# A change to a kernel

A Trainium2 kernel in raw Bass. Each change is traced through the code before it is run; then its result is given, and at the end why.

## The inputs

The reference program's inputs, by name, type and shape:

~~~text
L0_attn_x: float32 [1, 1024, 256]
L0_attn_Wq: float32 [256, 256]
L0_attn_bq: float32 [256]
L0_attn_Wk: float32 [256, 256]
L0_attn_bk: float32 [256]
L0_attn_Wv: float32 [256, 256]
L0_attn_bv: float32 [256]
L0_attn_Wo: float32 [256, 256]
L0_attn_bo: float32 [256]
L0_ffn_gate_w: float32 [16, 256]
L0_ffn_gate_b: float32 [16]
L0_ffn_w1: float32 [16, 176, 256]
L0_ffn_b1: float32 [16, 176]
L0_ffn_w2: float32 [16, 256, 176]
L0_ffn_b2: float32 [16, 256]
L0_ffn_w3: float32 [16, 176, 256]
L0_ffn_b3: float32 [16, 176]
L0_ffn_ws1: float32 [352, 256]
L0_ffn_bs1: float32 [352]
L0_ffn_ws2: float32 [256, 352]
L0_ffn_bs2: float32 [256]
L0_ffn_ws3: float32 [352, 256]
L0_ffn_bs3: float32 [352]
L1_attn_W_qkv: float32 [256, 3072]
L1_attn_W_out: float32 [2048, 256]
L1_attn_s: float32 [1, 8, 4]
L1_ffn_ln1_w: float32 [256]
L1_ffn_ln2_w: float32 [256]
L1_ffn_Wq: float32 [256, 256]
L1_ffn_Wk: float32 [256, 256]
L1_ffn_Wv: float32 [256, 256]
L1_ffn_Wo: float32 [256, 256]
L1_ffn_A: float32 [256, 16]
L1_ffn_B: float32 [16, 1024]
L1_ffn_W_in_base: float32 [1024, 256]
L1_ffn_W_up_base: float32 [1024, 256]
L1_ffn_W_down: float32 [256, 1024]
L2_attn_Wq: float32 [2048, 256]
L2_attn_Wk: float32 [2048, 256]
L2_attn_Wv: float32 [2048, 256]
L2_attn_Wg: float32 [2048, 256]
L2_attn_Wo: float32 [256, 2048]
L2_attn_Ws1: float32 [16, 256]
L2_attn_Ws2: float32 [1024, 16]
L2_attn_bs2: float32 [1024]
L2_attn_g_norm_weight: float32 [128]
L2_ffn_gate: float32 [256, 32]
L2_ffn_gate_up_proj: float32 [32, 256, 192]
L2_ffn_down_proj: float32 [32, 96, 256]
L3_attn_Wq: float32 [256, 256]
L3_attn_Wv: float32 [256, 256]
L3_attn_Wg: float32 [256, 256]
L3_attn_Wo: float32 [256, 256]
L3_attn_beta: float32 [16]
L3_attn_ln_g: float32 [256]
L3_attn_ln_b: float32 [256]
L3_ffn_gate_weight: float32 [16, 256]
L3_ffn_expert_bias: float32 [16]
L3_ffn_gate_proj: float32 [16, 128, 256]
L3_ffn_up_proj: float32 [16, 128, 256]
L3_ffn_down_proj: float32 [16, 256, 128]
L3_ffn_shared_gate: float32 [128, 256]
L3_ffn_shared_up: float32 [128, 256]
L3_ffn_shared_down: float32 [256, 128]
~~~

## The kernel

This version passes the check below. Parts that the changes do not touch are left out, as marked.

~~~python
import numpy as np
import concourse.bass as bass
from concourse import mybir
from contextlib import ExitStack
F32 = mybir.dt.float32
F32R = mybir.dt.float32r
BF16 = mybir.dt.bfloat16
ALU = mybir.AluOpType
ACT = mybir.ActivationFunctionType
AX = mybir.AxisListType
P = 128
T = 1024
# ... lines 13 to 15 left out
NH = T // HALF
TB = T // P
# ... lines 18 to 228 left out
def moe(nc, core, name, w_dram, n_chunks, n_ahead, kind=None, E=16, top_k=0, gate_w=None, bias_row=None, sel_w=None,
# ... lines 230 to 233 left out
    first = shared if routed else n_chunks
    with ExitStack() as ctx:
# ... lines 236 to 333 left out
        def plain(c):
            return not routed or (isinstance(c, int) and c < first)
# ... lines 336 to 361 left out
        def _(pe):
# ... lines 363 to 372 left out
            def down(k, slot, h):
                pe.wait_ge(hl_ready, k + 1)
                begin = isinstance(k, int) and k < 2
                for m in range(DC):
                    c0 = DN + m * P
                    for n, (w, x) in enumerate(((wh, hh), (wl, hh), (wh, hl))):
                        mm = pe.matmul(acc[m][h][:, :], w[:, slot, c0:c0 + P], x[:, h, :], start=begin and n == 0,
                                       stop=False, skip_group_check=True)
                mm.then_inc(y_done, 1)
            def gate_up(c, slot, h):
# ... lines 383 to 385 left out
                if routed and isinstance(c, int) and c == first + 1:
# ... lines 387 to 391 left out
            def spread_weights(c):
# ... lines 393 to 404 left out
                if b2_dram is not None:
                    pe.wait_ge(b2_split, 2)
                    for m in range(DC):
                        for h in range(NH):
                            for w in (b2h, b2l):
                                pe.matmul(acc[m][h][:, :], w[:, m * P:(m + 1) * P], cwr[:, half(h)], start=False,
                                          stop=False, skip_group_check=True)
            def products(c, i, slot):
                pe.wait_ge(w_split, c * 3 + 3)
                at_weights = routed and isinstance(c, int) and c == first
                after_weights = routed and isinstance(c, int) and c == first + 1
# ... lines 416 to 428 left out
        def _(act):
# ... lines 430 to 442 left out
            def high(c, h):
# ... lines 444 to 446 left out
                else:
                    act.wait_ge(h_ready, k - 2 * first + 1)
# ... lines 449 to 460 left out
            def rows(c, i, slot):
                act.wait_ge(w_split, c * 3 + 3)
                if routed and isinstance(c, int) and c == first:
# ... lines 464 to 474 left out
        def _(dve):
# ... lines 476 to 550 left out
            def times_weight(c, h):
                k = c * 2 + h
                dve.wait_ge(t_ready, k + 1)
                if isinstance(c, int) and c == first:
# ... lines 555 to 562 left out
            def rows(c, i, slot):
                if routed and isinstance(c, int) and c == first:
# ... lines 565 to 574 left out
                for h in range(NH):
# ... lines 576 to 580 left out
                    if routed and isinstance(c, int) and c == 0 and h == 1 and first > 1:
                        weigh()
                    low(c, h)
                if routed and isinstance(c, int) and c == 0 and first == 1:
                    weigh()
            if routed:
                scores()
                if not first:
# ... lines 589 to 597 left out
def gemm3(pe, out, wh, wl, xh, xl, first=True, last=True):
    n, total = 0, 3 * len(wh)
    for k in range(len(wh)):
        for w, x in ((wh[k], xh[k]), (wl[k], xh[k]), (wh[k], xl[k])):
            mm = pe.matmul(out, w, x, start=first and n == 0, stop=last and n == total - 1)
            n += 1
    return mm
def decay_attention(nc, core, w_dram, cols_dram, before):
    with ExitStack() as outer:
# ... lines 607 to 614 left out
        with ExitStack() as ctx:
# ... lines 616 to 624 left out
            def first_loads(sp):
                for j, (part, dram) in enumerate(srcs):
# ... lines 627 to 782 left out
        before(sync=first_loads, gpsimd=first_splits)
# ... lines 784 to 941 left out
def attend_causal(nc, core, name, qk, v, scale, masks_dram, before, sync, gpsimd):
# ... lines 943 to 946 left out
    NP = 12
    SLOTS = 3
    PLACES = ((0, 2), (1,), (0, 1), (2,))
    steps = [(w, kb) for w, (Q, h) in enumerate(UNITS) for kb in range(KEYS_OF[h])]
    visits = [(w, qb, s) for w, (Q, h) in enumerate(UNITS) for qb in range(4 * h, 4 * h + 4) for s in range(h + 1)]
    LAST_VISIT = [max(x for x, vi in enumerate(visits) if vi[0] == w) for w in range(len(UNITS))]
    LAST_STEP = [max(x for x, st in enumerate(steps) if st[0] == w) for w in range(len(UNITS))]
    def visits_by(g):
        return min(len(visits), (6, 7, 8, 10, 12, 14, 16)[g] if g < 7 else g + 10)
    after = [[] for _ in range(len(steps) + 6)]
# ... lines 957 to 970 left out
    for Q in range(2, QUADS):
        x = min(x for x, vi in enumerate(visits) if UNITS[vi[0]][0] == Q)
        first = min(g for g in range(len(steps)) if ("A", x) in after[g])
        for i in range(4):
            after[first - 3 + min(i, 2)].append(("P", 2 * Q + i // 2, i % 2))
    placed = [e for e in head if e[0] == "P"] + [e for es in after for e in es if e[0] == "P"]
    after = [[e for k in ("A", "MP", "DR") for e in es if e[0] in k] for es in after]
# ... lines 978 to 982 left out
    use = {e: u for u, e in enumerate(uses)}
    def width(g):
        w, kb = steps[g]
        h = UNITS[w][1]
        c0 = max(0, (kb - 4 * h) * P)
        return c0, HALF - c0, kb >= 4 * h
    with ExitStack() as ctx:
# ... lines 990 to 1021 left out
        def constants(pool):
# ... lines 1023 to 1025 left out
            for kind, places in enumerate(PLACES):
# ... lines 1027 to 1037 left out
        before(constants, sync=masks_in, gpsimd=masks, scalar=first_high, vector=first_low)
# ... lines 1039 to 1041 left out
        prob = sb("prob", [P, NP, HALF])
# ... lines 1043 to 1083 left out
        def _(pe):
# ... lines 1085 to 1126 left out
            def max_rows(w):
                wait_spare(pe, ("M", w))
                pe.wait_ge(m_steps, w + 1)
                ps = spare(("M", w))
                for i in range(8):
                    mm = pe.matmul(ps[:, i // 4, (i % 4) * P:(i % 4 + 1) * P], mpos[:, w % 2, i, :], nident[:, :],
                                   start=True, stop=True)
                mm.then_inc(a_ready, 1)
            def scores(g, p):
                w, kb = steps[g]
                Q, h = UNITS[w]
                c0, n, diag = width(g)
                if kb == 0 and p == 0:
# ... lines 1140 to 1143 left out
                for u in range(2):
                    t = 4 * g + 2 * p + u
                    rows = slice(64 * u, 64 * u + K)
                    mm = pe.matmul(core.bank[2 + t % 3][:, 0:n], kt[rows, 2 * (Q % SLOTS) + p, kb * P:(kb + 1) * P],
# ... lines 1148 to 1158 left out
            def values(g):
                w, kb = steps[g]
                Q, h = UNITS[w]
                c0, n, diag = width(g)
                if kb == 0 and w:
                    pe.wait_ge(ou_done, w)
                pe.wait_ge(p_ready, 4 * g + 4)
                for b in range(4):
                    mm = pe.matmul(core.bank[5][32 * b:32 * b + 32, c0:HALF], v[:, kb, 4 * Q + b, :],
                                   prob[:, (4 * g + b) % NP, 0:n], start=kb == 0, stop=kb == KEYS_OF[h] - 1,
                                   skip_group_check=True, tile_position=(0, 32 * b))
# ... lines 1170 to 1185 left out
            def others(events):
                for kind, x, *c in events:
                    if kind == "A":
                        maxima(x)
                    elif kind == "M":
                        max_rows(x)
# ... lines 1192 to 1210 left out
        def _(act):
# ... lines 1212 to 1228 left out
            for g in range(len(steps) + 6):
                if g < len(steps):
                    c0, n, diag = width(g)
                    for b in range(4):
                        t = 4 * g + b
                        if t >= NP:
                            act.wait_ge(av_done, (t - NP) // 4 + 1)
                        act.wait_ge(s_ready, t + 1)
                        act.activation(prob[:, t % NP, 0:n], core.bank[2 + t % 3][:, 0:n], ACT.Exp,
                                       scale=scale).then_inc(p_ready, 1)
                if 8 <= g < 10:
                    high(act, g - 6)
                for e in after[g]:
                    if e[0] == "P":
                        rounding(e[1], e[2])
                for w in range(len(UNITS)):
                    if LAST_STEP[w] + 1 == g:
                        act.wait_ge(av_done, g)
                        if w >= 2:
                            act.wait_ge(on_done, w - 1)
                        act.activation(ou[:, w % 2, :], core.bank[5][:, :], ACT.Copy).then_inc(ou_done, 1)
                    if LAST_STEP[w] + 4 == g:
                        act.wait_ge(r_steps, 2 * w + 2)
                        act.activation(rx[:, :, :, :], den[:, :, :].unsqueeze(3).to_broadcast([P, 4, 4, 32]),
                                       ACT.Copy).then_inc(rx_done, 1)
        @block.vector
        def _(dve):
            def maxima(x):
                w = visits[x][0]
                h = UNITS[w][1]
                qb, s, n, diag = seg(x)
                for p in range(2):
                    dve.wait_ge(a_ready, use["A", x, p] + 1)
                    dve.tensor_reduce(mseg[:, w % 2, 2 * p:2 * p + 2, qb % 4, s], spare(("A", x, p))[:, :, 0:n], AX.X,
                                      ALU.max).then_inc(a_read, 1)
                if LAST_VISIT[w] == x:
                    dve.wait_ge(a_read, 2 * x + 2)
                    if w >= 2:
                        dve.wait_ge(m_added, w - 1)
                    out = mpos[:, w % 2, :, 48:P:64].rearrange("p (a b) u -> p a u b", a=2)
                    got = mseg[:, w % 2, :, :, :].rearrange("p (a u) b s -> p a u b s", a=2)
                    for p in range(2):
                        step = dve.tensor_tensor(out[:, p], got[:, p, :, :, 0], got[:, p, :, :, h], ALU.max)
                    step.then_inc(m_steps, 1)
            def add_maxima(w):
                Q, h = UNITS[w]
                dve.wait_ge(a_ready, use["M", w] + 1)
                rows = qt[:, 2 * (Q % SLOTS):2 * (Q % SLOTS) + 2, half(h)]
                dve.tensor_tensor(rows, rows.bitcast(F32), spare(("M", w))[:, :, :], ALU.add).then_inc(m_added, 1)
            def invert(w):
                dve.wait_ge(a_ready, use["D", w] + 1)
                if w:
                    dve.wait_ge(rx_done, w)
                got = spare(("D", w))[:, 0, 16:HALF:32].rearrange("p (b a) -> p b a", b=4)
                dve.tensor_copy(den[:, :, :], got).then_inc(r_steps, 1)
                dve.wait_ge(r_steps, 2 * w + 1)
                dve.reciprocal(den[:, :, :], den[:, :, :]).then_inc(r_steps, 1)
            def scale_products(w):
                Q, h = UNITS[w]
                dve.wait_ge(a_ready, use["R", w] + 1)
                dve.wait_ge(ou_done, w + 1)
                dve.tensor_tensor(qk[:, Q, half(h)], ou[:, w % 2, :], spare(("R", w))[:, 0, :],
                                  ALU.mult).then_inc(on_done, 1)
            for kind, x, *_ in head:
                if kind == "A":
                    maxima(x)
                elif kind == "M":
                    add_maxima(x)
            for g in range(len(steps) + 6):
                for kind, x in [e for e in after[g] if e[0] in "AM"] + [e for e in after[g] if e[0] in "DR"]:
                    if kind == "A":
                        maxima(x)
                    elif kind == "M":
                        add_maxima(x)
                    elif kind == "D":
                        invert(x)
                    elif kind == "R":
                        scale_products(x)
            dve.wait_ge(on_done, len(UNITS))
def attend_window(nc, core, name, qk, k_dram, v, scale, groups, spread_dram, masks_dram, sink, before, sync, gpsimd):
# ... lines 1309 to 1315 stand in the diff
    BANDED = [(0, 0), (1, 0), (2, 0), (3, 0), (5, 1), (6, 1), (7, 1), (4, 0), (4, 1)]
    SEGS = [(OPEN[0], BANDED[0]), (BANDED[7],), (OPEN[1], BANDED[1]), (BANDED[8],)]
    SEGS += [(OPEN[x], BANDED[x]) for x in range(2, 7)]
    SEGS = [y for x in SEGS for y in x]
    GROUPS = [(0, 1), (2,), (3, 4), (5,), (6, 7), (8, 9), (10, 11), (12, 13), (14, 15)]
    HEAD = ((0, 1), (3, 4), (6, 7), (8, 9))
    LATE = (((2,), (5,), (10, 11)), ((12, 13), (14, 15)))
    FIRST = [k for g in HEAD for k in g] + [k for gs in LATE for g in gs for k in g]
    MW = 2 * P
    BAND = P + 64
# ... lines 1326 to 1332 stand in the diff
        return max(kb * P, h * HALF), min(kb * P + BAND, (h + 1) * HALF)
    def closed(i):
        lo, hi = band(*TILES[i])
        return lo < hi
    CLOSED = [i for i in range(len(TILES)) if closed(i)]
    order = [("A", 0, k) for g in HEAD for k in g] + [("M", 0)]
    for n in range(BATCHES + 1):
        for j in range(len(TILES) // 2):
            if n == 0 and j < 2:
                order += [("A", 0, k) for g in LATE[j] for k in g]
            if n == 0 and j == 2:
                order.append(("N", 0))
            if n + 1 < BATCHES:
                if j == 7:
                    order.append(("M", n + 1))
                order += [("A", n + 1, k) for g in groups_at(n, j) for k in g]
            if 0 < n and j in (1, 2, 4):
                order.append(({1: "D", 2: "T", 4: "R"}[j], n - 1))
    use = {key: u for u, key in enumerate(order)}
    def tile(n, i, a):
        return n * ROWS + i * PER + a
# ... lines 1354 to 1363 stand in the diff
        c_in, kn_in, prep, keys_out = sem("c_in"), sem("kn_in"), sem("prep"), sem("keys_out")
        band_closed = sem("band_closed")
        k0_in, k1_ones = (sem("k0_in0"), sem("k0_in1")), sem("k1_ones")
        q_in = [sem("q_in0"), sem("q_in1")]
        q_hi, q_lo, kn_steps, k1_act, k1_dve = sem("q_hi"), sem("q_lo"), sem("kn_steps"), sem("k1_act"), sem("k1_dve")
        a_ready, a_read, m_steps, m_rows, sinks = sem("a_ready"), sem("a_read"), sem("m_steps"), sem("m_rows"), sem("sinks")
        s_ready, p_ready, av_done, sum_done = sem("s_ready"), sem("p_ready"), sem("av_done"), sem("sum_done")
        ou_done, on_done, den_copied, r_steps, rx_done = sem("ou"), sem("on"), sem("den_copied"), sem("r_steps"), sem("rx")
        spread = sb("spread", [P, TB])
        open_ = sb("open", [P, BAND])
        mk_rows = sb("mk_rows", [P, 3 * P + 64], BF16)
        nident = sb("nident", [P, P])
        mpos = sb("mpos", [P, PER, 64], F32R)
        sk = sb("sk", [P, BATCHES * PER])
        sk8 = sb("sk8", [P, BATCHES * PER])
        st_q = sb("st_q", [P, PER, T])
        kn = sb("kn", [P, 2, PER, T], F32R)
        stage = sb("stage", [P, 2, HALF])
        mk_raw = stage[:, 0, 0:2 * MW].rearrange("p (u m) -> p u m", u=2)
        mk_rows_raw = stage[:, 1, 0:3 * P + 64]
        def load_queries(sp, n, a):
            for r in range(4):
                r0 = 64 * (r % 2) + 32 * a
                sp.dma_start(st_q[32 * r:32 * r + 32, a, :], qk[r0:r0 + 32, n, :]).then_inc(q_in[a], 16)
        def first_in(sp, written):
            sp.dma_start(mk_raw[:, :, :], masks_dram[:, 0:2 * MW].rearrange("p (u m) -> p u m", u=2)).then_inc(c_in, 16)
            sp.dma_start(mk_rows_raw, masks_dram[:, 2 * MW:2 * MW + 3 * P + 64]).then_inc(c_in, 16)
            sp.dma_start(spread[:, :], spread_dram).then_inc(c_in, 16)
            sp.dma_start(sk[:, :], sink.partition_broadcast(P)).then_inc(c_in, 16)
            written(sp, 0)
            for a in range(PER):
                load_queries(sp, 0, a)
            written(sp, NQ)
            for a in range(PER):
                for r in range(4):
                    r0 = 64 * (r % 2) + 32 * a
                    sp.dma_start(core.xn[32 * r:32 * r + 32, a, :], qk[r0:r0 + 32, NQ, :]).then_inc(k0_in[a], 16)
            for G in range(1, groups):
                written(sp, NQ + G)
                sp.dma_start(k_dram[G], qk[:, NQ + G, :]).then_inc(keys_out, 16)
        def constants(pool, written):
            pool.wait_ge(c_in, 64)
            pool.tensor_scalar(open_[:, :], mk_raw[:, 0, 0:BAND], 1e30, None, ALU.add).then_inc(prep, 1)
            pool.tensor_scalar(mk_rows[:, :], mk_rows_raw, 1.0, None, ALU.mult).then_inc(prep, 1)
            pool.memset(mpos[:, :, :].bitcast(F32), 0.0).then_inc(prep, 1)
            pool.tensor_scalar(sk8[:, :], sk[:, :], 1.0 / scale, None, ALU.mult).then_inc(prep, 1)
            pool.tensor_scalar(nident[:, :], core.ident[:, :], -1.0, None, ALU.mult).then_inc(prep, 1)
        def first_keys(dve, written):
            for a in range(PER):
                dve.wait_ge(k0_in[a], 64)
                dst, st = kn[:, 0, a, :], core.xn[:, a, :]
                dve.tensor_copy(dst, st).then_inc(kn_steps, 1)
                dve.wait_ge(kn_steps, 2 * a + 1)
                dve.tensor_tensor(dst[MR[a]], st[MR[a]], dst[MR[a]].bitcast(F32), ALU.subtract).then_inc(kn_steps, 1)
        before(sync=first_in, gpsimd=constants, vector=first_keys)
        mseg = sb("mseg", [P, PER, TB, NH])
        mrow = sb("mrow", [P, PER, TB])
        esink = sb("esink", [P, 2, PER, TB])
        den = sb("den", [P, TB, PER])
        dsum = sb("dsum", [P, HALF])
        prob = sb("prob", [P, 10, HALF])
        ql = sb("ql", [P, 2, PER, T], F32R)
        k1 = sb("k1", [P, PER, T], F32R)
        QA = (core.xh, core.xl)
        st_k = qk[:, NQ + 3, :]
        slot_of = [stage[:, x, :] for x in range(2)] + [prob[:, x, :] for x in range(10)] + [qk[:, NQ + 2, half(x)] for x in range(2)]
        sum_of = [qk[:, NQ, :], qk[:, NQ + 1, :], core.xn[:, 0, :]]
        sum_of = [m.rearrange("p (a q) -> p a q", a=PER) for m in sum_of]
        rx = core.xn[:, 1, :].rearrange("p (t a d) -> p t a d", t=TB, a=PER)
        ones = core.ones_r[:, 0:32].bitcast(F32)
        ring = (core.pair[0], core.pair[3])
        block = ctx.enter_context(nc.Block())
        def spare(key):
            return ring[use[key] % 2]
        def reads(n, k):
            return n * len(SEGS) + (k if n else FIRST.index(k)) + 1
        def rows_of(n, kind="M"):
            return PER * (n + (n > 0 or kind == "N"))
        def steps_of(n, kind="M"):
            return 2 * (n + (n > 0 or kind == "N"))
        def wait_spare(pe, key):
            u = use[key] - 2
            if u < 0:
                return
            kind, n = order[u][0], order[u][1]
            if kind == "A":
                pe.wait_ge(a_read, reads(n, order[u][2]))
            elif kind in "MN":
                pe.wait_ge(m_rows, rows_of(n, kind) + PER)
            elif kind == "D":
                pe.wait_ge(den_copied, n + 1)
            elif kind == "T":
                pe.wait_ge(r_steps, 2 * n + 1)
            else:
                pe.wait_ge(on_done, n + 1)
        def wait_weights(eng, n, i, a):
            eng.wait_ge(p_ready, tile(n, i, a) + 1)
            if closed(i):
                eng.wait_ge(band_closed, (n * len(CLOSED) + CLOSED.index(i)) * PER + a + 1)
        def queries_low(eng, n, a):
            eng.wait_ge(q_hi, PER * (n + 1) + a + 1 if n else PER * NH)
            eng.tensor_tensor(ql[HI[a], n % 2, a, :], st_q[HI[a], a, :], QA[n % 2][HI[a], a, :].bitcast(F32),
                              ALU.subtract).then_inc(q_lo, 1)
        @block.sync
        def _(sp):
            def keys(G, a):
                sp.wait_ge(kn_steps, G * 4 + 2 * a)
                if G == 1 and not a:
                    sp.wait_ge(keys_out, 16 * (groups - 1))
                for r in range(4):
                    r0 = 64 * (r % 2) + 32 * a
                    sp.dma_start(st_k[32 * r:32 * r + 32], k_dram[G, r0:r0 + 32, :]).then_inc(kn_in, 16)
            def queries(n):
                for a in range(PER):
                    sp.wait_ge(q_lo, (n - 1) * PER + a + 1)
                    load_queries(sp, n, a)
            queries(1)
            for n in range(BATCHES):
                G = n // 4 + 1
                if n % 4 in (1, 2) and G < groups:
                    keys(G, n % 4 - 1)
                if n + 2 < BATCHES:
                    queries(n + 2)
            sp.wait_ge(kn_steps, 4 * groups)
            sync(sp)
        @block.gpsimd
        def _(pool):
            for a in range(PER):
                one = core.ones_r[MR[a], 0:1].bitcast(F32).to_broadcast([64, T])
                pool.tensor_tensor(k1[MR[a], a, :], one, one, ALU.mult).then_inc(k1_ones, 1)
# ... lines 1494 to 1512 stand in the diff
            pool.wait_ge(s_ready, ROWS * (BATCHES - 1))
            gpsimd(pool)
        @block.tensor
        def _(pe):
            def maxima(n, k):
                qb, s = SEGS[k]
                G = n // 4
                if n == 0:
                    pe.wait_ge(q_hi, PER * (1 + qb // 4))
                elif k == 0:
                    pe.wait_ge(q_hi, PER * (n + 2))
                    if n % 4 == 0:
                        pe.wait_ge(kn_steps, G * 4 + 4)
                wait_spare(pe, ("A", n, k))
                ps = spare(("A", n, k))
                lo, hi = masked(k)
                for a in range(PER):
                    mm = pe.matmul(ps[:, a, :], QA[n % 2][HI[a], a, qb * P:(qb + 1) * P],
                                   kn[HI[a], G % 2, a, half(s)], start=True, stop=lo >= hi, tile_position=(64 * a, 0))
                if lo >= hi:
                    mm.then_inc(a_ready, 1)
            def masked(k):
                qb, s = SEGS[k]
                return max((qb + 1) * P - BAND, s * HALF), min((qb + 1) * P, (s + 1) * HALF)
            def mask_maxima(n, k):
                qb, s = SEGS[k]
                lo, hi = masked(k)
                if lo >= hi:
                    return
                ps = spare(("A", n, k))
                for c in range((lo - (qb + 1) * P + BAND) // 64, 3):
                    c0 = (qb + 1) * P - BAND + 64 * c
                    if c0 >= hi:
                        continue
                    for a in range(PER):
                        mm = pe.matmul(ps[:, a, c0 - s * HALF:c0 - s * HALF + 64], mk_rows[HI[a], c * P:(c + 1) * P],
                                       mk_rows[HI[a], 3 * P:3 * P + 64], start=False, stop=c0 + 64 == hi,
                                       tile_position=(64 * a, 0))
                mm.then_inc(a_ready, 1)
            def max_rows(n, kind="M"):
                wait_spare(pe, (kind, n))
                pe.wait_ge(m_steps, steps_of(n, kind) + 2)
                ps = spare((kind, n))
                for a in range(PER):
                    mm = pe.matmul(ps[MR[a], 0, 0:P], mpos[:, a, :].bitcast(F32), nident[:, :], start=True, stop=True,
                                   tile_position=(0, 64 - 64 * a))
                mm.then_inc(a_ready, 1)
            def scores(n, i, a):
                h, kb = TILES[i]
                G = n // 4
                t = tile(n, i, a)
                bank = core.bank[2 + t % 3]
                if i == 0:
                    pe.wait_ge(m_rows, rows_of(n) + a + 1)
                    pe.wait_ge(q_lo, PER * n + a + 1)
                if n == 0 and i == TB:
                    pe.wait_ge(m_rows, rows_of(n, "N") + a + 1)
                if i == 0 and a == 0:
                    if n == 0:
                        pe.wait_ge(k1_ones, PER)
                    if n % 4 == 0:
                        pe.wait_ge(k1_act, G + 1)
                        pe.wait_ge(k1_dve, G + 1)
                if t >= 3:
                    pe.wait_ge(p_ready, t - 2)
                keys = slice(kb * P, (kb + 1) * P)
                pe.matmul(bank[:, :], kn[:, G % 2, a, keys], QA[n % 2][:, a, half(h)], start=True, stop=False)
                pe.matmul(bank[:, :], k1[:, a, keys], ql[:, n % 2, a, half(h)], start=False,
                          stop=True).then_inc(s_ready, 1)
# ... lines 1582 to 1594 stand in the diff
                pe.wait_ge(sum_done, 26 * (n + 1))
                ps = spare(("D", n))
                for a in range(PER):
                    for h in range(NH):
                        r = 32 * (2 * a + h)
                        pe.matmul(ps[r:r + 32, 0, :], ones, sum_of[(2 * n + h) % 3][:, a, :], start=True,
                                  stop=h < NH - 1, tile_position=(0, r))
                for a in range(PER):
                    r = 32 * (2 * a + NH - 1)
                    wait_weights(pe, n, len(TILES) - 1, a)
                    mm = pe.matmul(ps[r:r + 32, 0, :], ones, slot_of[tile(n, len(TILES) - 1, a) % NP], start=False,
                                   stop=True, tile_position=(0, r))
                mm.then_inc(a_ready, 1)
            def sums_to_columns(n):
                wait_spare(pe, ("T", n))
                pe.wait_ge(den_copied, n + 1)
                ps = spare(("T", n))
                for b in range(4):
                    mm = pe.transpose(ps[:, 0, b * P:(b + 1) * P], dsum[:, b * P:(b + 1) * P], core.ident[:, :])
                mm.then_inc(a_ready, 1)
            def spread_inverse(n):
                wait_spare(pe, ("R", n))
                pe.wait_ge(rx_done, n + 1)
                ps = spare(("R", n))
                for b in range(TB):
                    mm = pe.transpose(ps[:, b // 4, (b % 4) * P:(b % 4 + 1) * P],
                                      rx[:, b, :, :].rearrange("p a d -> p (a d)"), core.ident[:, :])
                mm.then_inc(a_ready, 1)
            def visit(n, ks):
                for k in ks:
                    maxima(n, k)
                for k in ks:
                    mask_maxima(n, k)
            for ks in HEAD:
                visit(0, ks)
            max_rows(0)
            for n in range(BATCHES + 1):
                for j in range(len(TILES) // 2):
                    groups_now = groups_at(n, j) if n + 1 < BATCHES else []
                    if j == 0 and 0 < n and (n % 4 == 0 or n == BATCHES):
                        values(n - 1, 7)
                    if n < BATCHES:
                        for i in (2 * j, 2 * j + 1):
                            scores(n, i, 0)
                            scores(n, i, 1)
                        if n == 0 and j < 2:
                            for ks in LATE[j]:
                                visit(0, ks)
                        if n == 0 and j == 2:
                            max_rows(0, "N")
                        if j == 7 and n + 1 < BATCHES:
                            max_rows(n + 1)
                        for ks in groups_now[0:1]:
                            visit(n + 1, ks)
                        if j:
                            values(n, j - 1)
                        elif 0 < n and n % 4:
                            values(n - 1, 7)
                        for ks in groups_now[1:]:
                            visit(n + 1, ks)
                    if n and j == 1:
                        sums_over_keys(n - 1)
                    if n and j == 2:
                        sums_to_columns(n - 1)
                    if n and j == 4:
                        spread_inverse(n - 1)
        @block.scalar
        def _(act):
            def first_queries_high():
                for h in range(NH):
                    for a in range(PER):
                        act.wait_ge(q_in[a], 64)
                        act.activation(QA[0][:, a, half(h)], st_q[:, a, half(h)], ACT.Copy).then_inc(q_hi, 1)
            def queries_high(n):
                for a in range(PER):
                    act.wait_ge(q_in[a], 64 * (n + 1))
                    if n >= 2:
                        act.wait_ge(s_ready, ROWS * (n - 1))
                    act.activation(QA[n % 2][:, a, :], st_q[:, a, :], ACT.Copy).then_inc(q_hi, 1)
            def keys_again(G):
# ... lines 1675 to 1678 left out
            def weights(n, i, a):
                t = tile(n, i, a)
                if t >= NP:
                    act.wait_ge(av_done, t - NP + 1)
                    was, r = divmod(t - NP, ROWS)
                    if summed_by_tensor(r // PER):
                        act.wait_ge(a_ready, use["D", was] + 1)
                    else:
                        act.wait_ge(sum_done, sums(t - NP))
                act.wait_ge(s_ready, t + 1)
                act.activation(slot_of[t % NP], core.bank[2 + t % 3][:, :], ACT.Exp, scale=scale).then_inc(p_ready, 1)
# ... lines 1690 to 1703 left out
            for n in range(BATCHES + 1):
                for j in range(len(TILES) // 2):
                    if n and j == 1:
                        take_products(n - 1, 1)
                    if n < BATCHES and j == 5:
                        take_products(n, 0)
                    if n < BATCHES:
# ... lines 1711 to 1719 left out
                                       ACT.Copy).then_inc(rx_done, 1)
                    if n == 0 and j == 3:
                        sink_weights(0)
                    if n + 1 < BATCHES and j == 7:
                        sink_weights(n + 1)
                if n % 4 == 3 and n + 1 < BATCHES:
                    keys_again(n // 4 + 1)
                if n + 2 < BATCHES:
                    queries_high(n + 2)
        @block.vector
        def _(dve):
            def split_keys(G, a):
                dve.wait_ge(kn_in, 128 * (G - 1) + 64 * a + 64)
                if G >= 2:
                    dve.wait_ge(s_ready, ROWS * 4 * (G - 1))
                dst = kn[:, G % 2, a, :]
                dve.tensor_copy(dst, st_k).then_inc(kn_steps, 1)
                dve.wait_ge(kn_steps, G * 4 + 2 * a + 1)
                dve.tensor_tensor(dst[MR[a]], st_k[MR[a]], dst[MR[a]].bitcast(F32), ALU.subtract).then_inc(kn_steps, 1)
            def keys_again(G):
                dve.wait_ge(s_ready, ROWS * 4 * G)
                dve.tensor_copy(k1[HI[1], 1, :], kn[HI[1], G % 2, 1, :].bitcast(F32)).then_inc(k1_dve, 1)
            def maxima(n, k):
                qb, s = SEGS[k]
                dve.wait_ge(a_ready, use["A", n, k] + 1)
                dve.tensor_reduce(mseg[:, :, qb, s], spare(("A", n, k))[:, :, :], AX.X, ALU.max).then_inc(a_read, 1)
            def blocks(n, kind):
                return slice(0, TB) if n else slice(0, TB // NH) if kind == "M" else slice(TB // NH, TB)
            def close_bands(n, j):
                for i in (2 * j, 2 * j + 1):
                    if not closed(i):
                        continue
                    h, kb = TILES[i]
                    lo, hi = band(h, kb)
                    for a in range(PER):
                        t = tile(n, i, a)
                        part = slot_of[t % NP][:, lo - h * HALF:hi - h * HALF]
                        dve.wait_ge(p_ready, t + 1)
                        dve.tensor_tensor(part, part, open_[:, lo - kb * P:hi - kb * P], ALU.min).then_inc(band_closed, 1)
            def row_maxima(n, kind="M"):
                b = blocks(n, kind)
                count = b.stop - b.start
                dve.wait_ge(a_read, len(SEGS) * (n + 1) if n or kind == "N" else sum(len(g) for g in HEAD))
                if n:
                    dve.wait_ge(sinks, PER * n)
                dve.tensor_tensor(mrow[:, :, b], mseg[:, :, b, 0], mseg[:, :, b, 1], ALU.max).then_inc(m_steps, 1)
                dve.wait_ge(m_steps, steps_of(n, kind) + 1)
                low = sk8[:, n * PER:(n + 1) * PER].unsqueeze(2).to_broadcast([P, PER, count])
                dve.tensor_tensor(mpos[:, :, b], mrow[:, :, b], low, ALU.max).then_inc(m_steps, 1)
            def max_rows(n, kind="M"):
                b = blocks(n, kind)
                count = b.stop - b.start
                dve.wait_ge(a_ready, use[kind, n] + 1)
                ps = spare((kind, n))
                for a in range(PER):
                    dve.tensor_tensor(ql[MR[a], n % 2, a, b.start * P:b.stop * P].rearrange("p (t q) -> p t q", q=P),
                                      ps[MR[a], 0, 0:P].unsqueeze(1).to_broadcast([64, count, P]),
                                      spread[MR[a], b].unsqueeze(2).to_broadcast([64, count, P]),
                                      ALU.mult).then_inc(m_rows, 1)
            def invert(n):
                dve.wait_ge(a_ready, use["T", n] + 1)
                dve.wait_ge(sinks, PER * (n + 1))
                if n:
                    dve.wait_ge(rx_done, n)
                got = spare(("T", n))[:, 0, :].rearrange("p (b a h r) -> p h b a r", b=4, a=PER, h=NH)
                for_sink = esink[:, n % 2, :, :].rearrange("p a (h b) -> p h b a", h=NH)
                dve.tensor_tensor(den[:, :, :].rearrange("p (h b) a -> p h b a", h=NH), got[:, :, :, :, 0], for_sink,
                                  ALU.add).then_inc(r_steps, 1)
                dve.wait_ge(r_steps, 2 * n + 1)
                dve.reciprocal(den[:, :, :], den[:, :, :]).then_inc(r_steps, 1)
            def scale_products(n):
                dve.wait_ge(a_ready, use["R", n] + 1)
                dve.wait_ge(ou_done, 2 * n + 2)
                dve.tensor_tensor(qk[:, n, :], qk[:, n, :], spare(("R", n))[:, :, :].rearrange("p h q -> p (h q)"),
                                  ALU.mult).then_inc(on_done, 1)
            for ks in HEAD:
                for k in ks:
                    maxima(0, k)
            row_maxima(0)
            max_rows(0)
# ... lines 1800 to 1812 stand in the diff
                                maxima(0, k)
                    if n == 0 and j == 2:
                        row_maxima(0, "N")
                        max_rows(0, "N")
                    if n + 1 < BATCHES:
                        for ks in groups_at(n, j):
                            for k in ks:
                                maxima(n + 1, k)
                    if n + 1 < BATCHES and j == 1:
                        for a in range(PER):
                            queries_low(dve, n + 1, a)
                    if n % 4 in (1, 2) and G < groups and j == 7:
                        split_keys(G, n % 4 - 1)
                    if n and j == 2:
                        invert(n - 1)
                    if n and j == 4:
                        scale_products(n - 1)
                if n % 4 == 3 and n + 1 < BATCHES:
                    keys_again(G)
def out_product(nc, core, name, on, n_chunks, w_dram, bias, dst, add_x, before, room=None):
    with ExitStack() as ctx:
        sem = lambda n: nc.alloc_semaphore(f"{name}_{n}")
        sb = lambda n, shape, dt=F32: ctx.enter_context(nc.sbuf_tensor(f"{name}_{n}", shape, dt))
        SLOTS = 4 if n_chunks == 4 else 2
        w_in = [sem(f"w_in{x}") for x in range(SLOTS)]
        raw_free, w_split, oh_ready, ol_ready, y_done, y_half, added, b_in = map(
            sem, ("raw_free", "w_split", "oh", "ol", "y", "yh", "added", "b_in"))
        bc = sb("bc", [P, DC]) if bias is not None else None
        if room is None:
            raw, wh, wl = sb("raw", [P, SLOTS, D]), sb("wh", [P, SLOTS, D], F32R), sb("wl", [P, SLOTS, D], F32R)
        else:
            raw, wh, wl = room
        def split_weights(pool, c, i, slot):
            pool.wait_ge(w_in[slot], i * 16 + 16)
            core.pool_copy(pool, wh[:, slot, :], raw[:, slot, :]).then_inc(w_split, 1)
            pool.wait_ge(w_split, c * 2 + 1)
            pool.tensor_tensor(wl[:, slot, :], raw[:, slot, :], wh[:, slot, :].bitcast(F32),
                               ALU.subtract).then_inc(w_split, 1)
            pool.wait_ge(w_split, c * 2 + 2)
            pool.sem_inc(raw_free, 1)
        def first_loads(sp):
            for c in range(SLOTS):
                sp.dma_start(raw[:, c, :], w_dram[c]).then_inc(w_in[c], 16)
            if bias is not None:
                sp.dma_start(bc[:, :], bias).then_inc(b_in, 16)
        def first_splits(pool):
            for c in range(SLOTS):
                split_weights(pool, c, 0, c)
            if bias is not None:
                pool.wait_ge(b_in, 16)
        before(sync=first_loads, gpsimd=first_splits)
        oh = sb("ohi", [P, 2, T], F32R)
        ol = sb("olo", [P, 2, T], F32R)
        block = ctx.enter_context(nc.Block())
        def chunks(eng, body):
            for c in range(2):
                body(c, 0, c)
            if n_chunks > 4:
                with eng.Fori(0, (n_chunks - 4) // 2) as i:
                    for slot in range(2):
                        body(i * 2 + (2 + slot), i + 1, slot)
            for c in range(n_chunks - 2, n_chunks):
                body(c, c // 2, c % 2)
        if n_chunks > SLOTS:
            @block.sync
            def _(sp):
                with sp.Fori(0, (n_chunks - SLOTS) // SLOTS) as i:
                    for slot in range(SLOTS):
                        c = i * SLOTS + (SLOTS + slot)
                        sp.wait_ge(raw_free, i * SLOTS + (slot + 1))
                        sp.dma_start(raw[:, slot, :], w_dram[c]).then_inc(w_in[slot], 16)
            @block.gpsimd
            def _(pool):
                with pool.Fori(0, (n_chunks - SLOTS) // SLOTS) as i:
                    for slot in range(SLOTS):
                        c = i * SLOTS + (SLOTS + slot)
                        pool.wait_ge(y_done, i * SLOTS + (slot + 1))
                        split_weights(pool, c, i + 1, slot)
        @block.scalar
        def _(act):
# ... lines 1893 to 1921 left out
        def _(pe):
            def product(c, i, slot):
# ... lines 1924 to 1926 left out
                for h in range(NH):
                    pe.wait_ge(ol_ready, c * 2 + (h + 1))
                    for m in range(DC):
                        for n, (w, x) in enumerate(((wh, oh), (wl, oh), (wh, ol))):
                            mm = pe.matmul(core.bank[DC * h + m][:, :], w[:, w_slot, m * P:(m + 1) * P],
                                           x[:, slot, half(h)], start=begin and n == 0, stop=end and n == 2,
                                           skip_group_check=True)
# ... lines 1934 to 1959 left out
    bank_of, nth, emptying, before = {}, {}, {}, {}
# ... lines 1961 to 2736 left out
        before=lambda **ahead: norm(nc, core, "n3f", core.x, True, core.eps5, **ahead))
# ... lines 2738 to 2742 left out
        before=lambda **ahead: norm(nc, core, "n2f", core.x, True, core.eps5, **ahead))
# ... lines 2744 to 2747 left out
def small_attention(nc, core, name, a, key, on, dst, tables, v_bias, add_x, before, added=None):
# ... lines 2749 to 2759 left out
def layer1_attention(nc, core, a):
    with nc.sbuf_tensor("a1_qk", [P, 20, T], F32) as qk:
# ... lines 2762 to 2847 left out
        before=lambda **ahead: norm(nc, core, "n0f", core.x, True, core.eps5, **ahead))
# ... lines 2849 to 2879 left out
def expert_order(E, H, shared):
    each = P // E
    p = np.arange(P)
    own = [(p // each) * H + c * each + p % each for c in range(H // each)]
# ... lines 2884 to 2905 left out
def lay_out(inp):
# ... lines 2907 to 2978 left out
    E, H = 16, 176
# ... lines 2980 to 3010 left out
    E, H = 32, 96
# ... lines 3012 to 3020 left out
    E, H = 16, 128
# ... lines 3022 to 3040 left out
~~~

## The check

Each version is built for the chip and then run in the instruction-level simulator with its race detector on. The run must end, and the outputs must be finite and agree with the reference within bounds. A version can fail by a data race, a semaphore race, a deadlock, NaN or inf, wrong values, a read of memory that it has not written, or a refusal by the build. The simulator fills memory that was never written with NaN and refuses most reads of bytes that still belong to an earlier tile. The race detector takes semaphore waits and drains, with what follows from them, as order. Queue order serves between TensorE's matmuls and transposes, except in the row-tile case below; on another engine it does not order a compute instruction's write after an earlier compute instruction's read, whatever the distance. It also counts as data races, when nothing orders them, two engines on one PSUM bank and 32-partition quadrant, reads included; two matmuls from different row tiles of one tiling mode into one bank and quadrant; and two Pool instructions in which different Q7 cores both read or both write the same 16 partitions, the cores being counted from each operand's start partition. A wait on an engine's compute instruction covers its earlier compute instructions. Most reads of SBUF or PSUM bytes last written under another tensor's name are refused, padding included.

## Change 1, to the kernel above

~~~diff
--- before.py
+++ after.py
@@ -1309,7 +1309,7 @@
     NQ = 16
     PER = 2
     BATCHES = groups * 4
-    TILES = [(h, kb) for h in range(NH) for kb in range(TB)]
+    TILES = [(0, kb) for kb in (0, 4, 1, 5, 2, 6, 3, 7)] + [(1, kb) for kb in (4, 3, 5, 0, 6, 1, 7, 2)]
     ROWS = len(TILES) * PER
     NP = 14
     OPEN = [(0, 1), (1, 1), (2, 1), (3, 1), (5, 0), (6, 0), (7, 0)]
@@ -1326,7 +1326,7 @@
     HI = (slice(0, 64), slice(64, P))
     MR = (slice(64, P), slice(0, 64))
     def groups_at(n, j):
-        each = (1, 1, 2, 2, 1, 1, 1, 0) if n else (0, 0, 2, 2, 2, 2, 1, 0)
+        each = (1, 1, 2, 2, 2, 1, 0, 0) if n else (0, 0, 2, 2, 2, 2, 1, 0)
         g0 = sum(each[:j])
         return GROUPS[g0:g0 + each[j]]
     def band(h, kb):
@@ -1354,10 +1354,10 @@
     def sums(t):
         n, r = divmod(t, ROWS)
         i, a = divmod(r, PER)
-        h, kb = TILES[i]
-        return n * 26 + h * 14 + ((kb - 1) * PER + a + 1 if kb else a + 1)
+        h, p = divmod(i, TB)
+        return n * 26 + h * 14 + ((p - 1) * PER + a + 1 if p else a + 1)
     def summed_by_tensor(i):
-        return TILES[i] == (NH - 1, TB - 1)
+        return i == len(TILES) - 1
     with ExitStack() as ctx:
         sem = lambda n: nc.alloc_semaphore(f"{name}_{n}")
         sb = lambda n, shape, dt=F32: ctx.enter_context(nc.sbuf_tensor(f"{name}_{n}", shape, dt))
@@ -1494,19 +1494,20 @@
             for a in range(PER):
                 queries_low(pool, 0, a)
             for n in range(BATCHES):
-                for i, (h, kb) in enumerate(TILES):
-                    if not kb or summed_by_tensor(i):
+                for i in range(len(TILES)):
+                    h, p = divmod(i, TB)
+                    if not p or summed_by_tensor(i):
                         continue
                     for a in range(PER):
                         t = tile(n, i, a)
                         m = 2 * n + h
                         out = sum_of[m % 3][:, a, :]
-                        first = slot_of[(t - PER) % NP] if kb == 1 else out
-                        if kb == 1 and m >= 3:
+                        first = slot_of[(t - PER) % NP] if p == 1 else out
+                        if p == 1 and m >= 3:
                             pool.wait_ge(a_ready, use["D", (m - 3) // 2] + 1)
-                        if kb > 1:
+                        if p > 1:
                             pool.wait_ge(sum_done, sums(t - PER))
-                        if kb == 1:
+                        if p == 1:
                             wait_weights(pool, n, i - 1, a)
                         wait_weights(pool, n, i, a)
                         pool.tensor_tensor(out, first, slot_of[t % NP], ALU.add).then_inc(sum_done, 1)
@@ -1582,13 +1583,14 @@
             def values(n, j):
                 for i in (2 * j, 2 * j + 1):
                     h, kb = TILES[i]
+                    p = i % TB
                     for a in range(PER):
                         t = tile(n, i, a)
-                        if kb == 0 and a == 0 and 2 * n + h:
+                        if p == 0 and a == 0 and 2 * n + h:
                             pe.wait_ge(ou_done, 2 * n + h)
                         wait_weights(pe, n, i, a)
                         pe.matmul(core.bank[5][64 * a:64 * a + 64, :], v[:, kb, 2 * (n // 4) + a, :],
-                                  slot_of[t % NP], start=kb == 0, stop=kb == TB - 1, skip_group_check=True,
+                                  slot_of[t % NP], start=p == 0, stop=p == TB - 1, skip_group_check=True,
                                   tile_position=(0, 64 * a)).then_inc(av_done, 1)
             def sums_over_keys(n):
                 wait_spare(pe, ("D", n))
@@ -1800,13 +1802,14 @@
             for n in range(BATCHES + 1):
                 G = n // 4 + 1
                 for j in range(len(TILES) // 2):
+                    if n + 1 < BATCHES and j == 7:
+                        max_rows(n + 1)
                     if j and n < BATCHES:
                         close_bands(n, j - 1)
                     elif not j and n:
                         close_bands(n - 1, 7)
-                    if n + 1 < BATCHES and j == 7:
+                    if n + 1 < BATCHES and j == 6:
                         row_maxima(n + 1)
-                        max_rows(n + 1)
                     if n == 0 and j < 2:
                         for ks in LATE[j]:
                             for k in ks:
~~~

### Trace

**Step 1. Hunks in order.**
- Hunk 1: `TILES` gets a new key-block order, h=0 as 0,4,1,5,2,6,3,7 and h=1 as 4,3,5,0,6,1,7,2. It drives `scores`, `values`, `close_bands`, `CLOSED` and the pool sums.
- Hunk 2: `groups_at` row for n>0 becomes (1,1,2,2,2,1,0,0); the n=0 row stays (0,0,2,2,2,2,1,0). It drives `order`, `use`, and the visits on tensor and vector.
- Hunk 3: `sums` and `summed_by_tensor` go by position instead of `kb`; semaphore `sum_done`.
- Hunk 4: the Pool sum loop goes by p; buffers `sum_of` and `slot_of`.
- Hunk 5: `values` start/stop and the `ou_done` wait go by p; PSUM bank 5.
- Hunk 6: vector loop. `max_rows(n + 1)` moves to the top of j=7, before `close_bands`; `row_maxima(n + 1)` moves from j=7 to j=6. It touches `mseg`, `mrow`, `mpos`, `ql`, `m_steps`, `m_rows`.

**Step 2. New tile order and band closing.** `band(h, kb)` gives lo<hi for h=0 at kb 0..3 and for h=1 at kb 3 (512 to 576) and 4..7. The closed positions are therefore 0, 2, 4, 6, 8, 9, 10, 12, 14, nine in all. Does the wait match the increments? `close_bands` walks positions in rising order, a=0 then 1, skipping the ones not closed. `wait_weights` asks for `(n * len(CLOSED) + CLOSED.index(i)) * PER + a + 1`. For i=9, a=1, n=0 that is 5*2+2=12, and position 9 is the sixth closed one, so its second increment is the 12th. The count agrees, closed by `CLOSED.index(i)`.

Half order is kept: positions 0..7 are h=0 and 8..15 are h=1. The first h=1 score is at i=8, where `n == 0 and i == TB` waits for the "N" rows. That holds.

**Step 3. Pool sums.** Per batch the Pool skips p=0 and position 15. That leaves 7*2=14 for h=0 and 6*2=12 for h=1, 26 in all. `sums` at i=7, a=1 gives 6*2+2=14; at i=9, a=0 it gives 14+1=15; at i=14, a=1 it gives 14+5*2+2=26. `sums_over_keys` waits for `26 * (n + 1)`. At p=1, `first = slot_of[(t - PER) % NP]` is the slot of position i-1, covered by `wait_weights(pool, n, i - 1, a)`. At p=0, `sums` returns a+1, the same increment that consumes that slot at p=1. The tensor-summed tile stays position 15, which `sums_over_keys` reads as `len(TILES) - 1`. This is consistent.

**Step 4. values.** Accumulation into `core.bank[5]` starts at p=0 and stops at p=7, so positions 0 and 8 begin each half whatever their key block is. `v[:, kb, ...]` still takes the right key block. With the old test `kb == 0`, position 11 (kb=0) would have restarted the sum; the p test avoids that. The two a values write partitions 0-63 and 64-127, different quadrants. It closes on `start=p == 0`.

**Step 5. groups_at and ring order.** `GROUPS` has nine entries, and both rows total 9. `order` and tensor both take: LATE, N, M at j=7, A groups, then D, T, R. With the n>0 row the last group comes at j=5 and M at j=7, so M still follows every A of its batch. For n=0 the row has a 1 at j=6: `sum(each[:6])` is 8, so `GROUPS[8:9]` is (14, 15). M(1) comes at j=7, after it. Tensor order is right.

**Step 6. row_maxima at j=6.** Question: at that point, has vector issued every `maxima` that it waits on? Vector's order within one j is `max_rows` (j=7), `close_bands`, `row_maxima(n + 1)` (j=6), LATE, N, then `for ks in groups_at(n, j)` with `maxima(n + 1, k)`.

For n≥1 nothing is due at j=6 or j=7, so all 16 maxima are issued by j=5 and the wait can be met.

For n=0, `a_read` by hand: `SEGS` has 2+1+2+1+10=16 entries. Batch 0 gives 16 (HEAD 8, LATE 8). Batch 1 at j=2: groups 0,1 give 3, total 19. At j=3: groups 2,3 give 3, total 22. At j=4: groups 4,5 give 4, total 26. At j=5: groups 6,7 give 4, total 30. Then j=6: `close_bands(0, 5)`, then `row_maxima(1)`, whose wait is `len(SEGS) * (n + 1) if n`, that is 16*2=32.

The remaining two increments are `maxima(1, 14)` and `maxima(1, 15)`, at the foot of the same j=6 iteration on the same vector queue. The wait of 32 stands before them. The Trainium skill's PSUM page states that the VectorE queue is strict FIFO, so those reductions cannot pass the wait.

**Step 7. Can anything else raise a_read?** In the printed code of `attend_window`, the only increment of `a_read` is `maxima` on vector. Scalar lines 1675-1678, 1690-1703 and 1711-1719 are left out; nothing printed suggests an increment there, and such an increment would also upset `wait_spare`. `BATCHES = groups * 4` is at least 4, so the guard `n + 1 < BATCHES` holds at n=0.

**Step 8. What the rest does.** Tensor issues A(1,14) and A(1,15). Their ring waits need `reads(1, 12)`=29 and `reads(1, 13)`=30, both met. It goes on to j=7, and `max_rows(1)` waits for `m_steps` ≥ `steps_of(1)` + 2 = 6. Only M(0) and N(0) have given increments, 4 in all. The other two belong to the stuck `row_maxima(1)`. Tensor stops, and scalar, Pool and sync starve behind it. No engine frees vector.

**Step 9. max_rows first at j=7.** Could this alone form a cycle? Tensor's `max_rows` at j=7 follows scores of positions 14, 15 and `values(n, 5)`. The latter needs bands of positions 10, 11, closed by vector at j=6. Score t=31 needs `p_ready` 29, whose exp (t=28) reuses the slot of t=14 (position 7, not closed, already summed). Exp t=30 reuses t=16 (position 8), closed at j=5. No cycle arises here. No new operand kind appears; `row_maxima` and `max_rows` are unchanged inside.

**Step 10. Weighing.** The reordering of tiles, sums and products is consistent, and nothing before n=0, j=6 shows an unordered access. The one fault is certain on every schedule: at n=0, j=6, vector waits for `a_read` 32 while only 30 are issued, and the last two lie behind the wait on its own queue. The n>0 row was reshaped to end at j=5, but the n=0 row still ends at j=6. The forecast is a deadlock.

Verdict before the run: it deadlocks (chance of passing: 3 in 100).

### Result

The version deadlocked.

~~~text
DeadlockException: Deadlock detected!
simulate(): machine quiescent with 8 timeline(s) still parked — deadlock:
  Core 0: DVE waits for an instruction of its own.
  The program has branches, so an instruction said to be still to come may never run.
  Core 0: DVE is stuck at I-14516 (EventSemaphore, just before kernel.py:1767): a1h_a_read (Sem129) is 30 and must be >= 32. DVE I-14521 (TensorReduce, kernel.py:1747) would add 1, but comes 3 instructions after this wait, on the same engine; 225 more instructions would add to it.
  Core 0: PL is stuck at I-5584 (TensorTensor, kernel.py:1513): a1h_band_closed (Sem117) is 14 and must be >= 15. DVE I-14528 (TensorTensor, kernel.py:1760) would add 1, but comes 7 instructions after I-14516, where DVE is stuck; 273 more instructions would add to it.
  Core 0: SP is stuck at I-5342 (DMACopy, kernel.py:1387): a1h_q_lo (Sem124) is 4 and must be >= 5. DVE I-14546 (TensorTensor, kernel.py:1465) would add 1, but comes 16 instructions after I-14516, where DVE is stuck; 27 more instructions would add to it.
  Core 0: PE is stuck at I-7493 (EventSemaphore, just before kernel.py:1558): a1h_a_read (Sem129) is 30 and must be >= 31. DVE I-14521 (TensorReduce, kernel.py:1747) would add 1, but comes 3 instructions after I-14516, where DVE is stuck; 225 more instructions would add to it.
  Core 0: ACT is stuck at I-12210 (Activation, kernel.py:1697): a1h_m_steps (Sem130) is 4 and must be >= 6. DVE I-14517 (TensorTensor, kernel.py:1767) would 
~~~

## Trying a fix

Step 6 found it: DVE waits for `a1h_a_read` 32 at 30, in `row_maxima(1)`, ahead of its own `maxima`. Step 8 misses one detail: PE's 31 is `reads(1, 14)`, so `max_rows(1)` stops in `wait_spare`. The `n=0` row must issue all nine groups by `j=5`.

~~~diff
--- before.py
+++ after.py
@@ -1327,5 +1327,5 @@
     MR = (slice(64, P), slice(0, 64))
     def groups_at(n, j):
-        each = (1, 1, 2, 2, 2, 1, 0, 0) if n else (0, 0, 2, 2, 2, 2, 1, 0)
+        each = (1, 1, 2, 2, 2, 1, 0, 0) if n else (0, 0, 2, 2, 2, 3, 0, 0)
         g0 = sum(each[:j])
         return GROUPS[g0:g0 + each[j]]
~~~

The row still totals nine and starts at `j=2`, after the "N" rows have read `mseg`. The last group now precedes `row_maxima(1)`, so 32 is reached. `order`, tensor and vector all take the row, and `groups_now[1:]` accepts two groups. At `j=5` the vector engine closes positions 8 and 9 before these reductions, so `values(0, 4)` can go on. A second fault in a later batch or in left-out scalar code is the remaining risk. Chance of passing: 88 in 100.

The patched version passed the check.

The run confirms that with the patched row the wait is met and no fault shows behind it; the patched version was not run on a chip. The patch cures the fault and gives up only `(14, 15)`'s place at j=6. "must issue all nine groups by `j=5`" is too strong: for n=0, placing `row_maxima(1)` at j=7, just before `max_rows(1)`, would also put all 32 increments above the wait (not run). "misses one detail" is short: step 8 errs twice.

## Why change 1 failed

The deciding rule, from the code and the message: a wait cannot be met by a later instruction of its own in-order queue. The skill's PSUM page calls the VectorE queue strict FIFO, so a chip would hang too (not run). Before the change, both rows of `groups_at` ended at j=6 and `row_maxima(n + 1)` came at j=7, so every reduction that it counts stood above it on the queue.

The trace in hindsight. The forecast was right, by the true cause. Step 6 decided it; its counts recount correctly.

Step 8 is false in two places. "max_rows(1) waits for `m_steps` ≥ `steps_of(1)` + 2 = 6. ... Tensor stops": `wait_spare` comes first, and PE is stuck there. "scalar, Pool and sync starve behind it": ACT, PL and SP wait on `m_steps`, `band_closed` and `q_lo`, all to be raised by DVE, not by tensor.

Step 9 also errs, without effect on the verdict, in "bands of positions 10, 11": position 11 holds key block 0 and is not among the closed positions that step 2 lists, so only position 10 has a band to wait for.

Step 7 rested partly on left-out lines. The message's `q_lo` total, 4 + 1 + 27 = 32 at two a batch, gives 16 batches, and its 30 + 1 + 225 = 256 increments of `a_read` equal 16 batches of 16, so nothing unseen adds to `a_read`. The patched version settles the doubts of steps 2 to 5 and 9 for the simulator only.

To carry over. When a wait, or an instruction that raises its semaphore, is moved on an in-order engine's queue, count the increments issued above the wait on that queue and those that other engines can give without passing through it. Do so for each schedule row, the first-batch row included.
